# Audio encoder layer: patch projection, recurrent network, gated low-rank expert feed-forward

A Trainium2 kernel in raw Bass, and a series of changes to it. Each change is traced through the code, then its result is given.

The kernel is written with explicit semaphores, one instruction stream per engine, and splits time into chunks so that 128 partitions hold chunk and batch pairs. `GROUPS` groups of `G` = 4 steps pass through patch transposes, a projection with ReLU, batch statistics on the vector engine, and a layer norm whose powers gpsimd computes. The recurrence runs all chunks side by side after `WARM` = 20 warm-up steps, with tensor, vector and scalar alternating through `pre0`, `pre1`, `state0` and `state1`. A comparison of chunk boundaries then decides whether a sequential redo is needed. The last phase pipelines the output projection, second layer norm, gates and expert layers per group, and sync stores `o_sb` behind `out_ready` while the vector engine waits on `stored` before it reuses that buffer.

## The inputs

The reference program's inputs, by name, type and shape:

~~~text
x: float32 [8, 750, 23]
L0_tok_W: float32 [128, 115]
L0_tok_b: float32 [128]
L0_tok_gamma: float32 [128]
L0_tok_beta: float32 [128]
L0_attn_W_ih: float32 [256, 128]
L0_attn_W_hh: float32 [256, 256]
L0_attn_b_ih: float32 [256]
L0_attn_b_hh: float32 [256]
L0_attn_W_out: float32 [128, 256]
L0_attn_b_out: float32 [128]
L0_ffn_gate_w: float32 [4, 128]
L0_ffn_thr_w: float32 [1, 128]
L0_ffn_fc1_w: float32 [4, 128, 128]
L0_ffn_lora_A: float32 [4, 128, 16]
L0_ffn_lora_B: float32 [4, 16, 128]
L0_ffn_fc2_w: float32 [4, 128, 128]
~~~

## The kernel

This version passes the check below.

~~~python
from contextlib import ExitStack
import concourse.bass as bass
from concourse import mybir
ALU = mybir.AluOpType
ACT = mybir.ActivationFunctionType
AX_X = mybir.AxisListType.X
F32 = mybir.dt.float32
I32 = mybir.dt.int32
P = 128
EPS = 1e-5
def audio_tower(nc, x, tok_w, tok_b, tok_gamma, tok_beta, w_ih, w_hh, b_ih, b_hh, w_out, b_out,
                gate_w, thr_w, fc1_w, lora_a, lora_b, fc2_w, out):
    B, T, D = x.shape
    FEAT, PATCH = tok_w.shape
    CONTEXT = PATCH // D
    HID = w_hh.shape[0]
    KH = HID // P
    E, R = lora_a.shape[0], lora_a.shape[2]
    L = T - CONTEXT + 1
    CHUNKS = P // B
    G = 4
    STEPS = -(-L // (CHUNKS * G)) * G
    GROUPS = STEPS // G
    WARM = 20
    LAST = L - (CHUNKS - 1) * STEPS
    W = G * P
    XW = (G + CONTEXT - 1) * D
    ER = 32
    FULL = LAST // G
    CUT = LAST % G
    TOL = 2.0 ** -20
    assert KH == 2 and FEAT == P and E * ER == P and GROUPS % 2 == 0 and WARM % G == 0
    assert FULL % 2 == 0 and 0 < CUT < G and LAST > 0 and WARM // G == GROUPS // 2 - 1
    COLS = (CHUNKS - 1) * B
    with ExitStack() as ctx:
        def sb(name, shape, dt=F32):
            return ctx.enter_context(nc.sbuf_tensor(name, shape, dt))
        def sem(name):
            return ctx.enter_context(nc.semaphore(name))
        ident = sb("ident", [P, P])
        tokw_raw = sb("tokw_raw", [P, PATCH])
        vec_raw = sb("vec_raw", [8, P])
        wih_raw = sb("wih_raw", [P, KH, P])
        whh_raw = sb("whh_raw", [P, KH, HID])
        wout_raw = sb("wout_raw", [P, HID])
        fc1_raw = sb("fc1_raw", [P, E, P])
        fc2_raw = sb("fc2_raw", [P, E, P])
        gate_raw = sb("gate_raw", [ER, P])
        lorab_raw = sb("lorab_raw", [E * R, P])
        lora_a_sb = sb("lora_a_sb", [P, E, ER])
        tokw_t = sb("tokw_t", [PATCH, P])
        vecs = sb("vecs", [P, 8])
        bias_h = sb("bias_h", [P, KH])
        wih_t = sb("wih_t", [P, KH * P])
        whh_t = sb("whh_t", [P, KH * KH * P])
        wout_t = sb("wout_t", [P, KH * P])
        fc1_t = sb("fc1_t", [P, E * P])
        fc2_t = sb("fc2_t", [P, E * P])
        gate_t = sb("gate_t", [P, ER])
        lorab_t = sb("lorab_t", [P, E, ER])
        adapt = sb("adapt", [P, P])
        x_sb = sb("x_sb", [P, (STEPS + CONTEXT - 1) * D])
        x_piece = sb("x_piece", [P, 2, XW])
        patch_t = sb("patch_t", [PATCH, 2, W])
        y_sb = sb("y_sb", [P, GROUPS * W])
        bn_st = sb("bn_st", [P, GROUPS + 1, 6])
        bn_mv = sb("bn_mv", [P, 2])
        bn_tmp = sb("bn_tmp", [P, 2])
        bn_ab = sb("bn_ab", [P, 3])
        half_neg = sb("half_neg", [P, G])
        hb = sb("hb", [P, 2, W])
        ln_st = sb("ln_st", [P, 2, G, 6])
        ln_mv = sb("ln_mv", [P, 2, G, 2])
        ln_ve = sb("ln_ve", [P, 2, G])
        ln_rs = sb("ln_rs", [P, 2, G])
        z_sb = sb("z_sb", [P, 2, W])
        h_tok = sb("h_tok", [P, GROUPS * W])
        a_in = sb("a_in", [P, GROUPS * W])
        state = sb("state", [P, KH, STEPS + 1, P])
        h_feat = sb("h_feat", [P, W])
        z_feat = sb("z_feat", [P, W])
        logit_f = sb("logit_f", [P, P])
        g_in = sb("g_in", [P, G, E + 1])
        g_exp = sb("g_exp", [P, G, E + 1])
        g_max = sb("g_max", [P, G])
        g_den = sb("g_den", [P, 2, G])
        g_inv = sb("g_inv", [P, 2, G])
        g_p = sb("g_p", [P, G, E])
        g_w = sb("g_w", [P, G, E])
        g_wr = sb("g_wr", [P, G, E])
        g_sum = sb("g_sum", [P, G])
        g_sum1 = sb("g_sum1", [P, G])
        g_ws = sb("g_ws", [P, G])
        w_wide = sb("w_wide", [P, G, E, ER])
        w_feat = sb("w_feat", [P, W])
        hidden = sb("hidden", [P, E, W])
        low = sb("low", [P, W])
        o_sb = sb("o_sb", [P, W])
        diff = sb("diff", [P, KH, P])
        cmp_col = sb("cmp_col", [P, 4])
        ok_row = sb("ok_row", [1, P])
        ok_f = sb("ok_f", [1, 1])
        ok_i = sb("ok_i", [1, 1], I32)
        bank = [ctx.enter_context(nc.psum_tensor(f"bank{i}", [P, W], F32)) for i in range(8)]
        names = """ident_zero ident_made x_landed x_landed2 w_landed rnn_landed ffn_landed zeroed x_zeroed
            prep_done prep_copied adapt_done
            piece_ready patch_done patch_copied y_done y_ready bn_stats_done bn_step bn_pool
            hb_ready h_done h_kept ln_mv_ready ln_step z_ready z_done a_ready
            pre0 pre1 state0 state1
            diff_done diff_turned cmp_step cmp_turned ok_ready
            redo_pre redo_state redo_carry
            wout_done hf_ready h2_done h2_ready h2_stats mv2_ready ln2_step z2_ready z2_done zf_ready
            gate_sum gate_done logit_ready logit_turned gate_step exp_ready w_ready w_turned wf_ready
            fc1_done hidden_act hidden_dve low_done low_ready mix_done out_ready stored"""
        S = {n: sem(n) for n in names.split()}
        def wait_apart(eng, name, value):
            eng.wait_ge(S[name], value)
            eng.nop(nofuse=True)
        rb = [[bank[0], bank[1]], [bank[2], bank[3]]]
        block = ctx.enter_context(nc.Block())
        prep = [
            [(tokw_raw[:, :], P, PATCH), (vec_raw[:, :], 8, P)],
            [(wih_raw[:, m, :], P, P) for m in range(KH)],
            [(whh_raw[:, m, k * P:(k + 1) * P], P, P) for m in range(KH) for k in range(KH)],
            [(wout_raw[:, k * P:(k + 1) * P], P, P) for k in range(KH)]
            + [(gate_raw[:, :], ER, P), (lorab_raw[:, :], E * R, P)],
            [(fc1_raw[:, e, :], P, P) for e in range(E)],
            [(fc2_raw[:, e, :], P, P) for e in range(E)],
        ]
        PREP_LOADS = [("w_landed", 7), ("rnn_landed", 2), ("rnn_landed", 2), ("ffn_landed", 7),
                      ("ffn_landed", 7), ("ffn_landed", 7)]
        N_PREP = len(prep)
        @block.sync
        def _(sp):
            rows = STEPS + CONTEXT - 1
            early = (2 * G + CONTEXT - 1) * D
            def x_rows(a, b):
                sp.dma_start(x_sb[0:COLS, a:b], bass.AP(tensor=x.tensor, offset=a,
                             ap=[[STEPS * D, CHUNKS - 1], [T * D, B], [1, b - a]]))\
                    .then_inc(S["x_landed" if a == 0 else "x_landed2"], 16)
            x_rows(0, early)
            sp.dma_start(tokw_raw[:, :], tok_w).then_inc(S["w_landed"], 16)
            for r, v in ((0, tok_b), (1, tok_gamma), (2, tok_beta), (3, b_out)):
                sp.dma_start(vec_raw[r:r + 1, :], v.rearrange("(a d) -> a d", a=1)).then_inc(S["w_landed"], 16)
            sp.wait_ge(S["x_zeroed"], 1)
            sp.dma_start(x_sb[COLS:P, 0:(LAST + CONTEXT - 1) * D],
                         bass.AP(tensor=x.tensor, offset=(CHUNKS - 1) * STEPS * D,
                                 ap=[[T * D, B], [1, (LAST + CONTEXT - 1) * D]])).then_inc(S["x_landed"], 16)
            x_rows(early, rows * D)
            sp.dma_start(fc1_raw[:, :, :], fc1_w.rearrange("e h i -> h e i")).then_inc(S["ffn_landed"], 16)
            sp.dma_start(fc2_raw[:, :, :], fc2_w.rearrange("e d o -> d e o")).then_inc(S["ffn_landed"], 16)
            sp.wait_ge(S["zeroed"], 1)
            sp.dma_start(lora_a_sb[:, :, 0:R], lora_a.rearrange("e h r -> h e r")).then_inc(S["ffn_landed"], 16)
            sp.dma_start(lorab_raw[:, :], lora_b.rearrange("e r o -> (e r) o")).then_inc(S["ffn_landed"], 16)
            def store(c0, n_chunks, g, steps):
                sp.dma_start(
                    bass.AP(tensor=out.tensor, offset=(c0 * STEPS + G * g) * P,
                            ap=[[STEPS * P, n_chunks], [L * P, B], [1, steps * P]]),
                    o_sb[c0 * B:(c0 + n_chunks) * B, 0:steps * P]).then_inc(S["stored"], 16)
            with sp.Fori(0, FULL) as g:
                sp.wait_ge(S["out_ready"], g + 1)
                store(0, CHUNKS, g, G)
            sp.wait_ge(S["out_ready"], FULL + 1)
            store(0, CHUNKS - 1, FULL, G)
            store(CHUNKS - 1, 1, FULL, CUT)
            with sp.Fori(FULL + 1, GROUPS) as g:
                sp.wait_ge(S["out_ready"], g + 1)
                store(0, CHUNKS - 1, g, G)
            sp.wait_ge(S["stored"], 16 * (GROUPS + 1))
        @block.gpsimd
        def _(pool):
            nc.gpsimd.memset(ident[:, :], 0.0).then_inc(S["ident_zero"], 1)
            pool.wait_ge(S["ident_zero"], 1)
            nc.gpsimd.affine_select(out=ident[:, :], in_=ident[:, :], compare_op=ALU.not_equal, fill=1.0,
                                    base=0, pattern=[[-1, P]], channel_multiplier=1).then_inc(S["ident_made"], 1)
            nc.gpsimd.memset(half_neg[:, :], -0.5)
            pool.wait_ge(S["x_landed"], 32)
            def piece(g, half):
                nc.gpsimd.tensor_copy(x_piece[:, half, :], x_sb[:, bass.ds(g * (G * D), XW)])\
                    .then_inc(S["piece_ready"], 1)
            piece(0, 0)
            piece(1, 1)
            pool.wait_ge(S["x_landed2"], 16)
            with pool.Fori(1, GROUPS // 2) as p:
                for half in range(2):
                    pool.wait_ge(S["patch_done"], 2 * p + (half - 1))
                    piece(2 * p + half, half)
            pool.wait_ge(S["bn_step"], 1)
            nc.gpsimd.tensor_scalar(bn_tmp[:, 0:1], bn_mv[:, 1:2], EPS, None, ALU.add).then_inc(S["bn_pool"], 1)
            pool.wait_ge(S["bn_pool"], 1)
            nc.gpsimd.tensor_tensor(bn_tmp[:, 1:2], bn_tmp[:, 0:1], half_neg[:, 0:1], ALU.pow)\
                .then_inc(S["bn_pool"], 1)
            with pool.Fori(0, GROUPS // 2) as q:
                gp = (q + GROUPS // 4) % (GROUPS // 2)
                for half in range(2):
                    wait_apart(pool, "ln_mv_ready", 2 * q + half + 1)
                    nc.gpsimd.tensor_scalar(ln_ve[:, half, :], ln_mv[:, half, :, 1], EPS, None, ALU.add)\
                        .then_inc(S["ln_step"], 1)
                    pool.wait_ge(S["ln_step"], 4 * q + 2 * half + 1)
                    nc.gpsimd.tensor_tensor(ln_rs[:, half, :], ln_ve[:, half, :], half_neg[:, :], ALU.pow)\
                        .then_inc(S["ln_step"], 1)
            with pool.Fori(0, GROUPS) as g:
                wait_apart(pool, "mv2_ready", g + 1)
                nc.gpsimd.tensor_scalar(ln_ve[:, 0, :], ln_mv[:, 0, :, 1], EPS, None, ALU.add)\
                    .then_inc(S["ln2_step"], 1)
                pool.wait_ge(S["ln2_step"], 2 * g + 1)
                nc.gpsimd.tensor_tensor(ln_rs[:, 0, :], ln_ve[:, 0, :], half_neg[:, :], ALU.pow)\
                    .then_inc(S["ln2_step"], 1)
                pool.wait_ge(S["gate_step"], 10 * g + 10)
                wait_apart(pool, "w_turned", g)
                for j in range(G):
                    last = nc.gpsimd.tensor_scalar(
                        w_wide[:, j, :, :], g_wr[:, j, :].unsqueeze(2).to_broadcast([P, E, ER]),
                        g_ws[:, j:j + 1], None, ALU.mult)
                last.then_inc(S["w_ready"], 1)
        @block.scalar
        def _(act):
            for r, v in ((4, b_ih), (6, b_hh)):
                act.dma_start(vec_raw[r:r + 2, :], v.rearrange("(m h) -> m h", m=KH))\
                    .then_inc(S["w_landed"], 16)
            act.dma_start(wih_raw[:, :, :], w_ih.rearrange("(m h) i -> h m i", m=KH)).then_inc(S["rnn_landed"], 16)
            act.dma_start(whh_raw[:, :, :], w_hh.rearrange("(m h) i -> h m i", m=KH)).then_inc(S["rnn_landed"], 16)
            act.dma_start(wout_raw[:, :], w_out).then_inc(S["ffn_landed"], 16)
            act.wait_ge(S["zeroed"], 1)
            act.dma_start(gate_raw[0:E, :], gate_w).then_inc(S["ffn_landed"], 16)
            act.dma_start(gate_raw[E:E + 1, :], thr_w).then_inc(S["ffn_landed"], 16)
            def copied(dst, src):
                return nc.scalar.activation(dst, src, ACT.Copy)
            act.wait_ge(S["prep_done"], 1)
            copied(tokw_t[:, :], bank[0][0:PATCH, 0:P])
            copied(vecs[:, :], bank[0][:, P:P + 8]).then_inc(S["prep_copied"], 1)
            act.wait_ge(S["prep_copied"], 1)
            with act.Fori(0, GROUPS // 2) as p:
                for half in range(2):
                    act.wait_ge(S["y_done"], 2 * p + half + 1)
                    nc.scalar.activation(y_sb[:, bass.ds((2 * p + half) * W, W)], bank[6 + half][:, :],
                                         ACT.Relu, bias=vecs[:, 0:1]).then_inc(S["y_ready"], 1)
            act.wait_ge(S["prep_done"], 2)
            copied(wih_t[:, :], bank[1][:, 0:KH * P]).then_inc(S["prep_copied"], 1)
            act.wait_ge(S["prep_done"], 3)
            copied(whh_t[:, :], bank[2][:, :]).then_inc(S["prep_copied"], 1)
            act.wait_ge(S["prep_done"], 4)
            copied(wout_t[:, :], bank[3][:, 0:KH * P])
            copied(gate_t[:, :], bank[3][:, 2 * P:2 * P + ER])
            act.wait_ge(S["zeroed"], 1)
            copied(lorab_t[:, :, 0:R], bank[3][:, 3 * P:3 * P + E * R].rearrange("p (e r) -> p e r", e=E))\
                .then_inc(S["prep_copied"], 1)
            act.wait_ge(S["prep_done"], 5)
            copied(fc1_t[:, :], bank[4][:, :]).then_inc(S["prep_copied"], 1)
            act.wait_ge(S["prep_done"], 6)
            copied(fc2_t[:, :], bank[5][:, :]).then_inc(S["prep_copied"], 1)
            act.wait_ge(S["prep_done"], 7)
            copied(adapt[:, :], bank[6][:, 0:P]).then_inc(S["adapt_done"], 1)
            def bn_apply(g, half):
                nc.scalar.activation(hb[:, half, :], y_sb[:, bass.ds(g * W, W)], ACT.Identity,
                                     bias=bn_ab[:, 2:3], scale=bn_ab[:, 0:1]).then_inc(S["hb_ready"], 1)
            act.wait_ge(S["bn_step"], 4)
            def ln1_a(q, half, again):
                gp = (q + GROUPS // 4) % (GROUPS // 2)
                if again:
                    act.wait_ge(S["h_done"], 2 * q + half - 1)
                bn_apply(2 * gp + half, half)
            def ln1_b(q, half):
                gp = (q + GROUPS // 4) % (GROUPS // 2)
                act.wait_ge(S["z_done"], 2 * q + half + 1)
                copied(a_in[:, bass.ds((2 * gp + half) * W, W)], bank[6 + half][:, :]).then_inc(S["a_ready"], 1)
            def relu1(n, slot, a, src0, src1):
                act.wait_ge(S["pre1"], n + 1)
                nc.scalar.activation(state[:, 1, slot, a:a + src1], rb[1][src0][:, 0:src1], ACT.Relu,
                                     bias=bias_h[:, 1:2]).then_inc(S["state1"], 1)
            ln1_a(0, 0, False)
            ln1_a(0, 1, False)
            ln1_b(0, 0)
            ln1_b(0, 1)
            with act.Fori(0, WARM // G) as i:
                ln1_a(i + 1, 0, True)
                relu1(G * i, 1, B, 0, COLS)
                ln1_a(i + 1, 1, True)
                relu1(G * i + 1, 0, B, 1, COLS)
                relu1(G * i + 2, 1, B, 0, COLS)
                ln1_b(i + 1, 0)
                relu1(G * i + 3, 0, B, 1, COLS)
                ln1_b(i + 1, 1)
            with act.Fori(0, GROUPS) as g:
                for j in range(G):
                    relu1(WARM + G * g + j, bass.ds(G * g + j + 1, 1), 0, j % 2, P)
            def stage1(g):
                act.wait_ge(S["wout_done"], g + 1)
                act.wait_ge(S["h2_done"], g)
                nc.scalar.activation(h_feat[:, :], bank[0][:, :], ACT.Identity, bias=vecs[:, 3:4])\
                    .then_inc(S["hf_ready"], 1)
            def stage1b(g):
                act.wait_ge(S["z2_done"], g + 1)
                act.wait_ge(S["fc1_done"], E * g)
                copied(z_feat[:, :], bank[2][:, :]).then_inc(S["zf_ready"], 1)
            def stage2(g, more):
                act.wait_ge(S["gate_done"], g + 1)
                copied(logit_f[:, :], bank[3][:, 0:P]).then_inc(S["logit_ready"], 1)
                act.wait_ge(S["fc1_done"], E * g + 1)
                act.wait_ge(S["low_done"], g)
                nc.scalar.activation(hidden[:, 0, :], bank[4][:, :], ACT.Relu).then_inc(S["hidden_act"], 1)
                if more:
                    stage1(g + 1)
                act.wait_ge(S["gate_step"], 10 * g + 3)
                nc.scalar.activation(g_exp[:, :, :], g_in[:, :, :], ACT.Exp).then_inc(S["exp_ready"], 1)
                act.wait_ge(S["fc1_done"], E * g + 3)
                nc.scalar.activation(hidden[:, 2, :], bank[4][:, :], ACT.Relu).then_inc(S["hidden_act"], 1)
                act.wait_ge(S["fc1_done"], E * g + 4)
                nc.scalar.activation(hidden[:, 3, :], bank[5][:, :], ACT.Relu).then_inc(S["hidden_act"], 1)
                act.wait_ge(S["w_turned"], g + 1)
                act.wait_ge(S["low_ready"], g)
                copied(w_feat[:, :], bank[3][:, :]).then_inc(S["wf_ready"], 1)
                if more:
                    stage1b(g + 1)
            stage1(0)
            stage1b(0)
            with act.Fori(0, GROUPS - 1) as g:
                stage2(g, True)
            stage2(GROUPS - 1, False)
        @block.vector
        def _(dve):
            tail_cols = (LAST + CONTEXT - 1) * D
            nc.vector.memset(x_sb[96:P, tail_cols:], 0.0).then_inc(S["x_zeroed"], 1)
            nc.vector.memset(gate_raw[:, :], 0.0)
            nc.vector.memset(lora_a_sb[:, :, :], 0.0)
            nc.vector.memset(state[:, :, 0:2, :], 0.0)
            nc.vector.memset(lorab_t[:, :, :], 0.0).then_inc(S["zeroed"], 1)
            def patch_copy(g, half, again):
                dve.wait_ge(S["patch_done"], g + 1)
                if again:
                    dve.wait_ge(S["y_done"], g - 1)
                nc.vector.tensor_copy(patch_t[:, half, :], bank[4 + half][0:PATCH, :])\
                    .then_inc(S["patch_copied"], 1)
            def stats(g, kind):
                wait_apart(dve, "y_ready", g + 1)
                if kind == "full":
                    nc.vector.bn_stats(bn_st[:, bass.ds(g, 1), :], y_sb[:, bass.ds(g * W, W)])\
                        .then_inc(S["bn_stats_done"], 1)
                elif kind == "short":
                    v = y_sb[:, bass.ds(g * W, W)].rearrange("p (j c) -> p j c", j=G)
                    nc.vector.bn_stats(bn_st[:, bass.ds(g, 1), :], v[:, :, 0:COLS])\
                        .then_inc(S["bn_stats_done"], 1)
                else:
                    v = y_sb[:, g * W:(g + 1) * W].rearrange("p (j c) -> p j c", j=G)
                    nc.vector.bn_stats(bn_st[:, g, :], y_sb[:, g * W:g * W + CUT * P])
                    nc.vector.bn_stats(bn_st[:, GROUPS, :], v[:, CUT:G, 0:COLS]).then_inc(S["bn_stats_done"], 1)
            patch_copy(0, 0, False)
            patch_copy(1, 1, False)
            stats(0, "full")
            with dve.Fori(1, FULL // 2) as p:
                patch_copy(2 * p, 0, True)
                stats(2 * p - 1, "full")
                patch_copy(2 * p + 1, 1, True)
                stats(2 * p, "full")
            patch_copy(FULL, 0, True)
            stats(FULL - 1, "full")
            patch_copy(FULL + 1, 1, True)
            stats(FULL, "cut")
            with dve.Fori(FULL // 2 + 1, GROUPS // 2) as p:
                patch_copy(2 * p, 0, True)
                stats(2 * p - 1, "short")
                patch_copy(2 * p + 1, 1, True)
                stats(2 * p, "short")
            stats(GROUPS - 1, "short")
            dve.wait_ge(S["bn_stats_done"], GROUPS)
            nc.vector.bn_aggr(bn_mv[:, :], bn_st[:, :, :]).then_inc(S["bn_step"], 1)
            dve.wait_ge(S["prep_copied"], 1)
            nc.vector.tensor_tensor(bias_h[:, :], vecs[:, 4:6], vecs[:, 6:8], ALU.add)
            dve.wait_ge(S["bn_pool"], 2)
            nc.vector.tensor_tensor(bn_ab[:, 0:1], vecs[:, 1:2], bn_tmp[:, 1:2], ALU.mult).then_inc(S["bn_step"], 1)
            dve.wait_ge(S["bn_step"], 2)
            nc.vector.tensor_tensor(bn_ab[:, 1:2], bn_mv[:, 0:1], bn_ab[:, 0:1], ALU.mult).then_inc(S["bn_step"], 1)
            dve.wait_ge(S["bn_step"], 3)
            nc.vector.tensor_tensor(bn_ab[:, 2:3], vecs[:, 2:3], bn_ab[:, 1:2], ALU.subtract)\
                .then_inc(S["bn_step"], 1)
            def ln1_stats(q, half):
                gp = (q + GROUPS // 4) % (GROUPS // 2)
                dve.wait_ge(S["h_done"], 2 * q + half + 1)
                for j in range(G):
                    nc.vector.bn_stats(ln_st[:, half, j, :], bank[4 + half][:, j * P:(j + 1) * P])
                nc.vector.tensor_copy(h_tok[:, bass.ds((2 * gp + half) * W, W)], bank[4 + half][:, :])\
                    .then_inc(S["h_kept"], 1)
                wait_apart(dve, "h_kept", 2 * q + half + 1)
                for j in range(G):
                    last = nc.vector.bn_aggr(ln_mv[:, half, j, :], ln_st[:, half, j, :])
                last.then_inc(S["ln_mv_ready"], 1)
            def ln1_norm(q, half, again):
                gp = (q + GROUPS // 4) % (GROUPS // 2)
                dve.wait_ge(S["ln_step"], 4 * q + 2 * half + 2)
                if again:
                    dve.wait_ge(S["z_done"], 2 * q + half - 1)
                for j in range(G):
                    last = nc.vector.tensor_scalar(
                        z_sb[:, half, j * P:(j + 1) * P],
                        h_tok[:, bass.ds((2 * gp + half) * W + j * P, P)],
                        ln_mv[:, half, j, 0:1], ln_rs[:, half, j:j + 1], ALU.subtract, ALU.mult)
                last.then_inc(S["z_ready"], 1)
            def relu0(n, slot, a, parity, cols):
                dve.wait_ge(S["pre0"], n + 1)
                nc.vector.tensor_scalar(state[:, 0, slot, a:a + cols], rb[0][parity][:, 0:cols],
                                        bias_h[:, 0:1], 0.0, ALU.add, ALU.max).then_inc(S["state0"], 1)
            ln1_stats(0, 0)
            ln1_stats(0, 1)
            ln1_norm(0, 0, False)
            ln1_norm(0, 1, False)
            with dve.Fori(0, WARM // G) as i:
                relu0(G * i, 1, B, 0, COLS)
                ln1_stats(i + 1, 0)
                relu0(G * i + 1, 0, B, 1, COLS)
                ln1_stats(i + 1, 1)
                relu0(G * i + 2, 1, B, 0, COLS)
                ln1_norm(i + 1, 0, True)
                relu0(G * i + 3, 0, B, 1, COLS)
                ln1_norm(i + 1, 1, True)
            with dve.Fori(0, GROUPS) as g:
                for j in range(G):
                    relu0(WARM + G * g + j, bass.ds(G * g + j + 1, 1), 0, j % 2, P)
            dve.wait_ge(S["state0"], WARM + STEPS)
            dve.wait_ge(S["state1"], WARM + STEPS)
            nc.vector.tensor_tensor(diff[:, :, 0:COLS], state[:, :, 0, B:P], state[:, :, STEPS, 0:COLS],
                                    ALU.subtract).then_inc(S["diff_done"], 1)
            dve.wait_ge(S["diff_turned"], 1)
            turned = [bank[i][0:COLS, 0:KH * P] for i in (4, 5)]
            nc.vector.tensor_reduce(cmp_col[0:COLS, 0:1], turned[0], AX_X, ALU.max)
            nc.vector.tensor_reduce(cmp_col[0:COLS, 1:2], turned[0], AX_X, ALU.min)
            nc.vector.tensor_reduce(cmp_col[0:COLS, 2:3], turned[1], AX_X, ALU.max).then_inc(S["cmp_step"], 1)
            dve.wait_ge(S["cmp_step"], 1)
            nc.vector.scalar_tensor_tensor(cmp_col[0:COLS, 3:4], cmp_col[0:COLS, 1:2], -1.0,
                                           cmp_col[0:COLS, 0:1], ALU.mult, ALU.max).then_inc(S["cmp_step"], 1)
            dve.wait_ge(S["cmp_step"], 2)
            nc.vector.scalar_tensor_tensor(diff[0:COLS, 0, 0:1], cmp_col[0:COLS, 2:3], TOL,
                                           cmp_col[0:COLS, 3:4], ALU.mult, ALU.is_ge).then_inc(S["cmp_step"], 1)
            dve.wait_ge(S["cmp_turned"], 1)
            nc.vector.tensor_reduce(ok_f[:, :], bank[6][0:1, 0:COLS], AX_X, ALU.min).then_inc(S["cmp_step"], 1)
            dve.wait_ge(S["cmp_step"], 4)
            nc.vector.tensor_copy(ok_i[:, :], ok_f[:, :]).then_inc(S["ok_ready"], 1)
            dve.wait_ge(S["ok_ready"], 1)
            ok = dve.value_load(ok_i[0:1, 0:1], min_val=0, max_val=1)
            with dve.If(ok == 0):
                def redo_step(n, s, col):
                    dve.wait_ge(S["redo_pre"], n + 1)
                    for m in range(KH):
                        last = nc.vector.tensor_scalar(
                            state[:, m, bass.ds(s + 1, 1), bass.ds(col, B)], bank[m][:, 0:B],
                            bias_h[:, m:m + 1], 0.0, ALU.add, ALU.max)
                    last.then_inc(S["redo_state"], 1)
                with dve.Fori(0, CHUNKS - 1) as c:
                    with dve.Fori(0, STEPS) as s:
                        redo_step(c * STEPS + s, s, c * B)
                    dve.wait_ge(S["redo_state"], (c + 1) * STEPS)
                    nc.vector.tensor_copy(state[:, :, 0, bass.ds(c * B + B, B)],
                                          state[:, :, STEPS, bass.ds(c * B, B)]).then_inc(S["redo_carry"], 1)
                with dve.Fori(0, STEPS) as s:
                    redo_step((CHUNKS - 1) * STEPS + s, s, COLS)
            dve.end_ifs()
            def stage1(g):
                dve.wait_ge(S["h2_done"], g + 1)
                nc.vector.tensor_tensor(h_tok[:, bass.ds(g * W, W)], bank[1][:, :],
                                        h_tok[:, bass.ds(g * W, W)], ALU.add).then_inc(S["h2_ready"], 1)
                wait_apart(dve, "h2_ready", g + 1)
                for j in range(G):
                    last = nc.vector.bn_stats(ln_st[:, 0, j, :], h_tok[:, bass.ds(g * W + j * P, P)])
                last.then_inc(S["h2_stats"], 1)
                wait_apart(dve, "h2_stats", g + 1)
                for j in range(G):
                    last = nc.vector.bn_aggr(ln_mv[:, 0, j, :], ln_st[:, 0, j, :])
                last.then_inc(S["mv2_ready"], 1)
            def stage1b(g):
                dve.wait_ge(S["ln2_step"], 2 * g + 2)
                dve.wait_ge(S["z2_done"], g)
                for j in range(G):
                    last = nc.vector.tensor_scalar(
                        z_sb[:, 0, j * P:(j + 1) * P], h_tok[:, bass.ds(g * W + j * P, P)],
                        ln_mv[:, 0, j, 0:1], ln_rs[:, 0, j:j + 1], ALU.subtract, ALU.mult)
                last.then_inc(S["z2_ready"], 1)
            def bc(v, n):
                return v.unsqueeze(2).to_broadcast([P, G, n])
            def gates(g):
                k = 10 * g
                def step(n, instr):
                    instr.then_inc(S["gate_step"], 1)
                    dve.wait_ge(S["gate_step"], k + n)
                dve.wait_ge(S["logit_turned"], g + 1)
                lg = bank[3][:, P:2 * P].rearrange("p (j c) -> p j c", j=G)
                step(1, nc.vector.tensor_reduce(g_max[:, :], lg[:, :, 0:E], AX_X, ALU.max))
                step(2, nc.vector.tensor_tensor(g_in[:, :, 0:E], lg[:, :, 0:E], bc(g_max[:, :], E), ALU.subtract))
                nc.vector.tensor_scalar(g_in[:, :, E], lg[:, :, E], -1.0, None, ALU.mult).then_inc(S["gate_step"], 1)
            def gates_b(g):
                k = 10 * g
                def step(n, instr):
                    instr.then_inc(S["gate_step"], 1)
                    dve.wait_ge(S["gate_step"], k + n)
                dve.wait_ge(S["exp_ready"], g + 1)
                nc.vector.tensor_reduce(g_den[:, 0, :], g_exp[:, :, 0:E], AX_X, ALU.add)
                step(4, nc.vector.tensor_scalar(g_den[:, 1, :], g_exp[:, :, E], float(E), float(E),
                                                ALU.mult, ALU.add))
                step(5, nc.vector.reciprocal(g_inv[:, :, :], g_den[:, :, :]))
                step(6, nc.vector.tensor_tensor(g_p[:, :, :], g_exp[:, :, 0:E], bc(g_inv[:, 0, :], E), ALU.mult))
                step(7, nc.vector.tensor_tensor(g_w[:, :, :], g_p[:, :, :], bc(g_inv[:, 1, :], E), ALU.subtract))
                step(8, nc.vector.tensor_scalar(g_wr[:, :, :], g_w[:, :, :], 0.0, None, ALU.max))
                nc.vector.tensor_reduce(g_sum[:, :], g_wr[:, :, :], AX_X, ALU.add).then_inc(S["gate_sum"], 1)
                dve.wait_ge(S["gate_sum"], 2 * g + 1)
                nc.vector.scalar_tensor_tensor(g_sum1[:, :], g_sum[:, :], 0.0, g_sum[:, :],
                                               ALU.is_equal, ALU.add).then_inc(S["gate_sum"], 1)
                dve.wait_ge(S["gate_sum"], 2 * g + 2)
                nc.vector.reciprocal(g_ws[:, :], g_sum1[:, :]).then_inc(S["gate_step"], 2)
            def stage2(g, more, stores):
                gates(g)
                dve.wait_ge(S["fc1_done"], E * g + 2)
                dve.wait_ge(S["low_done"], g)
                nc.vector.tensor_scalar(hidden[:, 1, :], bank[5][:, :], 0.0, None, ALU.max)\
                    .then_inc(S["hidden_dve"], 1)
                gates_b(g)
                if more:
                    stage1(g + 1)
                    stage1b(g + 1)
                dve.wait_ge(S["wf_ready"], g + 1)
                dve.wait_ge(S["low_done"], g + 1)
                dve.wait_ge(S["mix_done"], g)
                nc.vector.tensor_tensor(low[:, :], bank[6][:, :], w_feat[:, :], ALU.mult).then_inc(S["low_ready"], 1)
                dve.wait_ge(S["mix_done"], g + 1)
                dve.wait_ge(S["stored"], 16 * (g + stores))
                nc.vector.tensor_tensor(o_sb[:, :], bank[7][:, :], h_tok[:, bass.ds(g * W, W)], ALU.add)\
                    .then_inc(S["out_ready"], 1)
            stage1(0)
            stage1b(0)
            with dve.Fori(0, FULL + 1) as g:
                stage2(g, True, 0)
            with dve.Fori(FULL + 1, GROUPS - 1) as g:
                stage2(g, True, 1)
            stage2(GROUPS - 1, False, 1)
        @block.tensor
        def _(pe):
            def turn(b, n):
                name, loads = PREP_LOADS[n]
                pe.wait_ge(S[name], 16 * loads)
                for i, (src, rows, cols) in enumerate(prep[n]):
                    last = nc.tensor.transpose(bank[b][0:cols, i * P:i * P + rows], src, ident[0:rows, 0:rows])
                last.then_inc(S["prep_done"], 1)
            pe.wait_ge(S["ident_made"], 1)
            turn(0, 0)
            def patches(g, half, again):
                pe.wait_ge(S["piece_ready"], g + 1)
                if again:
                    pe.wait_ge(S["patch_copied"], g - 1)
                for j in range(G):
                    last = nc.tensor.transpose(bank[4 + half][0:PATCH, j * P:(j + 1) * P],
                                               x_piece[:, half, j * D:j * D + PATCH], ident[:, :])
                last.then_inc(S["patch_done"], 1)
            def tdnn(g, half, again):
                pe.wait_ge(S["patch_copied"], g + 1)
                if again:
                    pe.wait_ge(S["y_ready"], g - 1)
                nc.tensor.matmul(bank[6 + half][:, :], tokw_t[:, :], patch_t[:, half, :], start=True, stop=True)\
                    .then_inc(S["y_done"], 1)
            patches(0, 0, False)
            patches(1, 1, False)
            pe.wait_ge(S["prep_copied"], 1)
            tdnn(0, 0, False)
            patches(2, 0, True)
            tdnn(1, 1, False)
            patches(3, 1, True)
            tdnn(2, 0, True)
            with pe.Fori(2, GROUPS // 2) as p:
                patches(2 * p, 0, True)
                tdnn(2 * p - 1, 1, True)
                patches(2 * p + 1, 1, True)
                tdnn(2 * p, 0, True)
            tdnn(GROUPS - 1, 1, True)
            for n in range(1, N_PREP):
                if n == 4:
                    pe.wait_ge(S["patch_copied"], GROUPS)
                turn(n, n)
            pe.wait_ge(S["prep_copied"], N_PREP)
            pe.wait_ge(S["y_ready"], GROUPS)
            for e in range(E):
                last = nc.tensor.matmul(bank[6][ER * e:ER * (e + 1), 0:P], lorab_t[:, e, :],
                                        fc2_t[:, e * P:(e + 1) * P], start=True, stop=True)
            last.then_inc(S["prep_done"], 1)
            pe.wait_ge(S["adapt_done"], 1)
            def ln1_turn(q, half, again):
                pe.wait_ge(S["hb_ready"], 2 * q + half + 1)
                if again:
                    pe.wait_ge(S["h_kept"], 2 * q + half - 1)
                for j in range(G):
                    last = nc.tensor.transpose(bank[4 + half][:, j * P:(j + 1) * P],
                                               hb[:, half, j * P:(j + 1) * P], ident[:, :])
                last.then_inc(S["h_done"], 1)
            def ln1_back(q, half, again):
                pe.wait_ge(S["z_ready"], 2 * q + half + 1)
                if again:
                    pe.wait_ge(S["a_ready"], 2 * q + half - 1)
                for j in range(G):
                    last = nc.tensor.transpose(bank[6 + half][:, j * P:(j + 1) * P],
                                               z_sb[:, half, j * P:(j + 1) * P], ident[:, :])
                last.then_inc(S["z_done"], 1)
            def project(parity, col, cols):
                for m in range(KH):
                    nc.tensor.matmul(rb[m][parity][:, 0:cols], wih_t[:, m * P:(m + 1) * P],
                                     a_in[:, bass.ds(col, cols)], start=True, stop=False)
            def recur(n, parity, rhs, cols):
                for k in range(KH):
                    pe.wait_ge(S["state0" if k == 0 else "state1"], n)
                    for m in range(KH):
                        mm = nc.tensor.matmul(rb[m][parity][:, 0:cols], whh_t[:, (m * KH + k) * P:(m * KH + k + 1) * P],
                                              rhs(k), start=False, stop=(k == KH - 1))
                        if k == KH - 1:
                            mm.then_inc(S["pre0" if m == 0 else "pre1"], 1)
            ln1_turn(0, 0, False)
            ln1_turn(0, 1, False)
            ln1_back(0, 0, False)
            ln1_back(0, 1, False)
            pe.wait_ge(S["a_ready"], 2)
            WARM_COL = (STEPS - WARM) * P
            project(0, WARM_COL, COLS)
            pe.wait_ge(S["zeroed"], 1)
            with pe.Fori(0, WARM // G - 1) as i:
                for j in range(G):
                    recur(G * i + j, j % 2, lambda k: state[:, k, j % 2, B:P], COLS)
                    if j == G - 1:
                        pe.wait_ge(S["a_ready"], i + 3)
                    project((j + 1) % 2, WARM_COL + (G * i + j + 1) * P, COLS)
                    (ln1_turn if j < 2 else ln1_back)(i + 1, j % 2, True)
            i = WARM // G - 1
            for j in range(G):
                recur(G * i + j, j % 2, lambda k: state[:, k, j % 2, B:P], COLS)
                if j < G - 1:
                    project((j + 1) % 2, WARM_COL + (G * i + j + 1) * P, COLS)
                (ln1_turn if j < 2 else ln1_back)(i + 1, j % 2, True)
            project(0, 0, P)
            def main_steps(g, more):
                for j in range(G):
                    recur(WARM + G * g + j, j % 2, lambda k: state[:, k, bass.ds(G * g + j, 1), :], P)
                    if j < G - 1 or more:
                        if j == G - 1:
                            pe.wait_ge(S["a_ready"], GROUPS)
                        project((j + 1) % 2, (G * g + j + 1) * P, P)
            with pe.Fori(0, GROUPS - 1) as g:
                main_steps(g, True)
            main_steps(GROUPS - 1, False)
            pe.wait_ge(S["diff_done"], 1)
            for k in range(KH):
                nc.tensor.transpose(bank[4][0:COLS, k * P:(k + 1) * P], diff[:, k, 0:COLS], ident[:, :])
                last = nc.tensor.transpose(bank[5][0:COLS, k * P:(k + 1) * P], state[:, k, STEPS, 0:COLS],
                                           ident[:, :])
            last.then_inc(S["diff_turned"], 1)
            pe.wait_ge(S["cmp_step"], 3)
            nc.tensor.transpose(bank[6][0:1, 0:COLS], diff[0:COLS, 0, 0:1], ident[0:COLS, 0:COLS])\
                .then_inc(S["cmp_turned"], 1)
            pe.wait_ge(S["ok_ready"], 1)
            ok = pe.value_load(ok_i[0:1, 0:1], min_val=0, max_val=1)
            with pe.If(ok == 0):
                def redo_step(n, s, col):
                    pe.wait_ge(S["redo_state"], n)
                    for m in range(KH):
                        nc.tensor.matmul(bank[m][:, 0:B], wih_t[:, m * P:(m + 1) * P],
                                         a_in[:, bass.ds(s * P + col, B)], start=True, stop=False)
                        for k in range(KH):
                            last = nc.tensor.matmul(
                                bank[m][:, 0:B], whh_t[:, (m * KH + k) * P:(m * KH + k + 1) * P],
                                state[:, k, bass.ds(s, 1), bass.ds(col, B)], start=False, stop=(k == KH - 1))
                    last.then_inc(S["redo_pre"], 1)
                with pe.Fori(0, CHUNKS - 1) as c:
                    wait_apart(pe, "redo_carry", c)
                    with pe.Fori(0, STEPS) as s:
                        redo_step(c * STEPS + s, s, c * B)
                pe.wait_ge(S["redo_carry"], CHUNKS - 1)
                with pe.Fori(0, STEPS) as s:
                    redo_step((CHUNKS - 1) * STEPS + s, s, COLS)
                pe.wait_ge(S["redo_state"], CHUNKS * STEPS)
            pe.end_ifs()
            def w_out_sum(g):
                pe.wait_ge(S["hf_ready"], g)
                for k in range(KH):
                    mm = nc.tensor.matmul(bank[0][:, :], wout_t[:, k * P:(k + 1) * P],
                                          state[:, k, bass.ds(G * g + 1, G), :], start=(k == 0), stop=(k == KH - 1))
                mm.then_inc(S["wout_done"], 1)
            def turn4(dst, src, wait, value, done):
                pe.wait_ge(S[wait], value)
                for j in range(G):
                    last = nc.tensor.transpose(dst[:, j * P:(j + 1) * P], src(j), ident[:, :])
                last.then_inc(S[done], 1)
            def h_turn(g):
                pe.wait_ge(S["h2_ready"], g)
                turn4(bank[1], lambda j: h_feat[:, j * P:(j + 1) * P], "hf_ready", g + 1, "h2_done")
            def z_turn(g):
                pe.wait_ge(S["zf_ready"], g)
                turn4(bank[2], lambda j: z_sb[:, 0, j * P:(j + 1) * P], "z2_ready", g + 1, "z2_done")
            def fc1(g, e):
                if e == 2:
                    pe.wait_ge(S["hidden_act"], 3 * g + 1)
                elif e == 3:
                    pe.wait_ge(S["hidden_dve"], g + 1)
                elif e == 0:
                    pe.wait_ge(S["hidden_act"], 3 * g)
                nc.tensor.matmul(bank[4 + e % 2][:, :], fc1_t[:, e * P:(e + 1) * P], z_feat[:, :],
                                 start=True, stop=True).then_inc(S["fc1_done"], 1)
            def stage2(g, more):
                pe.wait_ge(S["zf_ready"], g + 1)
                pe.wait_ge(S["wf_ready"], g)
                for j in range(G):
                    last = nc.tensor.matmul(bank[3][ER * j:ER * (j + 1), 0:P], gate_t[:, :],
                                            z_feat[:, j * P:(j + 1) * P], start=True, stop=True)
                last.then_inc(S["gate_done"], 1)
                fc1(g, 0)
                pe.wait_ge(S["logit_ready"], g + 1)
                nc.tensor.transpose(bank[3][:, P:2 * P], logit_f[:, :], ident[:, :]).then_inc(S["logit_turned"], 1)
                fc1(g, 1)
                if more:
                    w_out_sum(g + 1)
                fc1(g, 2)
                if more:
                    h_turn(g + 1)
                fc1(g, 3)
                turn4(bank[3], lambda j: w_wide[:, j, :, :], "w_ready", g + 1, "w_turned")
                pe.wait_ge(S["hidden_act"], 3 * g + 3)
                pe.wait_ge(S["hidden_dve"], g + 1)
                pe.wait_ge(S["low_ready"], g)
                for e in range(E):
                    last = nc.tensor.matmul(bank[6][ER * e:ER * (e + 1), :], lora_a_sb[:, e, :], hidden[:, e, :],
                                            start=True, stop=True)
                last.then_inc(S["low_done"], 1)
                if more:
                    z_turn(g + 1)
                pe.wait_ge(S["low_ready"], g + 1)
                pe.wait_ge(S["out_ready"], g)
                for j in range(G):
                    last = nc.tensor.matmul(bank[7][:, j * P:(j + 1) * P], low[:, j * P:(j + 1) * P], adapt[:, :],
                                            start=True, stop=True)
                last.then_inc(S["mix_done"], 1)
            w_out_sum(0)
            h_turn(0)
            z_turn(0)
            with pe.Fori(0, GROUPS - 1) as g:
                stage2(g, True)
            stage2(GROUPS - 1, False)
_INS = ['x', 'L0_tok_W', 'L0_tok_b', 'L0_tok_gamma', 'L0_tok_beta', 'L0_attn_W_ih', 'L0_attn_W_hh',
        'L0_attn_b_ih', 'L0_attn_b_hh', 'L0_attn_W_out', 'L0_attn_b_out', 'L0_ffn_gate_w', 'L0_ffn_thr_w',
        'L0_ffn_fc1_w', 'L0_ffn_lora_A', 'L0_ffn_lora_B', 'L0_ffn_fc2_w']
def kernel(**inputs):
    import numpy as _np
    import concourse.bacc as _bacc
    from concourse import mybir as _mybir
    from concourse.bass_utils import run_bass_kernel_spmd as _run
    nc = _bacc.Bacc("TRN2", target_bir_lowering=False, num_devices=1)
    arrays, args = {}, []
    for name in _INS:
        a = _np.ascontiguousarray(inputs[name])
        arrays[f"in_{name}_dram"] = a
        args.append(nc.dram_tensor(f"in_{name}_dram", a.shape, _mybir.dt.from_np(a.dtype), kind="ExternalInput").ap())
    B, T, D = inputs['x'].shape
    O, F = inputs['L0_tok_W'].shape
    out = nc.dram_tensor("out_dram", (B, T - F // D + 1, O), _mybir.dt.float32, kind="ExternalOutput").ap()
    audio_tower(nc, *args, out)
    r = _run(nc, [arrays], core_ids=[0])
    return r.results[0]["out_dram"]
~~~

## The check

Each version is built for the chip and then run in the instruction-level simulator with its race detector on. The run must end, and the outputs must be finite and agree with the reference within bounds. A version can fail by a data race (a PSUM bank conflict among them), a semaphore race, a deadlock, NaN or inf, wrong values, a read of memory that it has not written, or a refusal by the build. The simulator fills memory that was never written with NaN and refuses most reads of bytes that still belong to an earlier tile.

## Change 1, to the kernel above

~~~diff
--- before.py
+++ after.py
@@ -102,7 +102,7 @@
         ok_f = sb("ok_f", [1, 1])
         ok_i = sb("ok_i", [1, 1], I32)
         bank = [ctx.enter_context(nc.psum_tensor(f"bank{i}", [P, W], F32)) for i in range(8)]
-        names = """ident_zero ident_made x_landed x_landed2 w_landed rnn_landed ffn_landed zeroed x_zeroed
+        names = """ident_made x_landed x_landed2 w_landed rnn_landed ffn_landed zeroed x_zeroed
             prep_done prep_copied adapt_done
             piece_ready patch_done patch_copied y_done y_ready bn_stats_done bn_step bn_pool
             hb_ready h_done h_kept ln_mv_ready ln_step z_ready z_done a_ready
@@ -115,7 +115,7 @@
         S = {n: sem(n) for n in names.split()}
         def wait_apart(eng, name, value):
             eng.wait_ge(S[name], value)
-            eng.nop(nofuse=True)
+            eng.wait_ge(S["ident_made"], 1)
         rb = [[bank[0], bank[1]], [bank[2], bank[3]]]
         block = ctx.enter_context(nc.Block())
         prep = [
@@ -127,7 +127,7 @@
             [(fc1_raw[:, e, :], P, P) for e in range(E)],
             [(fc2_raw[:, e, :], P, P) for e in range(E)],
         ]
-        PREP_LOADS = [("w_landed", 7), ("rnn_landed", 2), ("rnn_landed", 2), ("ffn_landed", 7),
+        PREP_LOADS = [("w_landed", 6), ("rnn_landed", 2), ("rnn_landed", 2), ("ffn_landed", 7),
                       ("ffn_landed", 7), ("ffn_landed", 7)]
         N_PREP = len(prep)
         @block.sync
@@ -149,7 +149,6 @@
             x_rows(early, rows * D)
             sp.dma_start(fc1_raw[:, :, :], fc1_w.rearrange("e h i -> h e i")).then_inc(S["ffn_landed"], 16)
             sp.dma_start(fc2_raw[:, :, :], fc2_w.rearrange("e d o -> d e o")).then_inc(S["ffn_landed"], 16)
-            sp.wait_ge(S["zeroed"], 1)
             sp.dma_start(lora_a_sb[:, :, 0:R], lora_a.rearrange("e h r -> h e r")).then_inc(S["ffn_landed"], 16)
             sp.dma_start(lorab_raw[:, :], lora_b.rearrange("e r o -> (e r) o")).then_inc(S["ffn_landed"], 16)
             def store(c0, n_chunks, g, steps):
@@ -169,8 +168,8 @@
             sp.wait_ge(S["stored"], 16 * (GROUPS + 1))
         @block.gpsimd
         def _(pool):
-            nc.gpsimd.memset(ident[:, :], 0.0).then_inc(S["ident_zero"], 1)
-            pool.wait_ge(S["ident_zero"], 1)
+            nc.gpsimd.memset(ident[:, :], 0.0).then_inc(S["zeroed"], 1)
+            pool.wait_ge(S["zeroed"], 1)
             nc.gpsimd.affine_select(out=ident[:, :], in_=ident[:, :], compare_op=ALU.not_equal, fill=1.0,
                                     base=0, pattern=[[-1, P]], channel_multiplier=1).then_inc(S["ident_made"], 1)
             nc.gpsimd.memset(half_neg[:, :], -0.5)
@@ -221,7 +220,7 @@
             act.dma_start(wih_raw[:, :, :], w_ih.rearrange("(m h) i -> h m i", m=KH)).then_inc(S["rnn_landed"], 16)
             act.dma_start(whh_raw[:, :, :], w_hh.rearrange("(m h) i -> h m i", m=KH)).then_inc(S["rnn_landed"], 16)
             act.dma_start(wout_raw[:, :], w_out).then_inc(S["ffn_landed"], 16)
-            act.wait_ge(S["zeroed"], 1)
+            act.wait_ge(S["zeroed"], 2)
             act.dma_start(gate_raw[0:E, :], gate_w).then_inc(S["ffn_landed"], 16)
             act.dma_start(gate_raw[E:E + 1, :], thr_w).then_inc(S["ffn_landed"], 16)
             def copied(dst, src):
@@ -242,7 +241,7 @@
             act.wait_ge(S["prep_done"], 4)
             copied(wout_t[:, :], bank[3][:, 0:KH * P])
             copied(gate_t[:, :], bank[3][:, 2 * P:2 * P + ER])
-            act.wait_ge(S["zeroed"], 1)
+            act.wait_ge(S["zeroed"], 2)
             copied(lorab_t[:, :, 0:R], bank[3][:, 3 * P:3 * P + E * R].rearrange("p (e r) -> p e r", e=E))\
                 .then_inc(S["prep_copied"], 1)
             act.wait_ge(S["prep_done"], 5)
@@ -504,7 +503,7 @@
                                                ALU.is_equal, ALU.add).then_inc(S["gate_sum"], 1)
                 dve.wait_ge(S["gate_sum"], 2 * g + 2)
                 nc.vector.reciprocal(g_ws[:, :], g_sum1[:, :]).then_inc(S["gate_step"], 2)
-            def stage2(g, more, stores):
+            def stage2(g, more):
                 gates(g)
                 dve.wait_ge(S["fc1_done"], E * g + 2)
                 dve.wait_ge(S["low_done"], g)
@@ -519,16 +518,14 @@
                 dve.wait_ge(S["mix_done"], g)
                 nc.vector.tensor_tensor(low[:, :], bank[6][:, :], w_feat[:, :], ALU.mult).then_inc(S["low_ready"], 1)
                 dve.wait_ge(S["mix_done"], g + 1)
-                dve.wait_ge(S["stored"], 16 * (g + stores))
+                dve.wait_ge(S["stored"], 16 * g)
                 nc.vector.tensor_tensor(o_sb[:, :], bank[7][:, :], h_tok[:, bass.ds(g * W, W)], ALU.add)\
                     .then_inc(S["out_ready"], 1)
             stage1(0)
             stage1b(0)
-            with dve.Fori(0, FULL + 1) as g:
-                stage2(g, True, 0)
-            with dve.Fori(FULL + 1, GROUPS - 1) as g:
-                stage2(g, True, 1)
-            stage2(GROUPS - 1, False, 1)
+            with dve.Fori(0, GROUPS - 1) as g:
+                stage2(g, True)
+            stage2(GROUPS - 1, False)
         @block.tensor
         def _(pe):
             def turn(b, n):
@@ -613,7 +610,7 @@
             pe.wait_ge(S["a_ready"], 2)
             WARM_COL = (STEPS - WARM) * P
             project(0, WARM_COL, COLS)
-            pe.wait_ge(S["zeroed"], 1)
+            pe.wait_ge(S["zeroed"], 2)
             with pe.Fori(0, WARM // G - 1) as i:
                 for j in range(G):
                     recur(G * i + j, j % 2, lambda k: state[:, k, j % 2, B:P], COLS)
~~~

The change drops `ident_zero` for `zeroed`, replaces the nop in `wait_apart` with a wait on `ident_made`, lowers the `w_landed` load count, removes sync's `zeroed` wait and merges the vector engine's store-aware loops. Two things are to be checked: whether six loads' worth of `w_landed` covers every load into `tokw_raw` and `vec_raw`, and whether the memset of `lora_a_sb` is ordered before its load.

`w_landed` collects seven loads: `tokw_raw` and four rows of `vec_raw` from sync, and `b_ih` and `b_hh` from scalar, 7 x 16 = 112. `turn(0, 0)` now waits for 96, so one load can still be writing what it transposes. `lora_a_sb` is cleared by the vector engine's third memset, while sync's last wait ahead of the load is `x_zeroed`, which the first memset raises. Neither place holds.

A third place is met before them. `zeroed` now has two increments, from gpsimd's memset of `ident` and from the vector engine's fifth memset, of `lorab_t`. Neither engine waits for the other before its increment. `pool.wait_ge(S["zeroed"], 1)` is meant for the `ident` memset, yet the vector engine's increment satisfies it equally.

Both increments end memsets at the heads of their streams, with no wait ahead. The two faults above show only when DMA data moves, and the `stored` wait, one store short after group `FULL`, belongs to the last phase. So the wait before `affine_select` no longer proves that `ident` was cleared.

Verdict: it fails with a semaphore race.

Result: the version failed with a semaphore race.

~~~text
SemaphoreRace: DVE (I-474) increments semaphore 106:zeroed from 1 to 2 and is not ordered after Pool (I-109)'s wait for it >= 1, which can be met by Pool (I-105) (incremented it to 1) and also by this update: on hardware the wait may pass after either.
~~~

## Change 2, to the kernel above

~~~diff
--- before.py
+++ after.py
@@ -504,7 +504,7 @@
                                                ALU.is_equal, ALU.add).then_inc(S["gate_sum"], 1)
                 dve.wait_ge(S["gate_sum"], 2 * g + 2)
                 nc.vector.reciprocal(g_ws[:, :], g_sum1[:, :]).then_inc(S["gate_step"], 2)
-            def stage2(g, more, stores):
+            def stage2(g, more):
                 gates(g)
                 dve.wait_ge(S["fc1_done"], E * g + 2)
                 dve.wait_ge(S["low_done"], g)
@@ -519,16 +519,14 @@
                 dve.wait_ge(S["mix_done"], g)
                 nc.vector.tensor_tensor(low[:, :], bank[6][:, :], w_feat[:, :], ALU.mult).then_inc(S["low_ready"], 1)
                 dve.wait_ge(S["mix_done"], g + 1)
-                dve.wait_ge(S["stored"], 16 * (g + stores))
+                dve.wait_ge(S["stored"], 16 * g)
                 nc.vector.tensor_tensor(o_sb[:, :], bank[7][:, :], h_tok[:, bass.ds(g * W, W)], ALU.add)\
                     .then_inc(S["out_ready"], 1)
             stage1(0)
             stage1b(0)
-            with dve.Fori(0, FULL + 1) as g:
-                stage2(g, True, 0)
-            with dve.Fori(FULL + 1, GROUPS - 1) as g:
-                stage2(g, True, 1)
-            stage2(GROUPS - 1, False, 1)
+            with dve.Fori(0, GROUPS - 1) as g:
+                stage2(g, True)
+            stage2(GROUPS - 1, False)
         @block.tensor
         def _(pe):
             def turn(b, n):
~~~

The change removes the `stores` argument of the vector engine's `stage2`, waits for `stored` at 16 * g in every group, and merges its two loops into one. Two things are to be checked: whether that wait covers every store still reading `o_sb` in groups after `FULL`, and whether `out_ready` still counts one increment per group for sync's stores.

Each store adds 16 to `stored`. Sync issues one store for every group except `FULL`, which takes two, `store(0, CHUNKS - 1, FULL, G)` and `store(CHUNKS - 1, 1, FULL, CUT)`. The asserts give `GROUPS` = 12, so there are 13 stores. Up to g = `FULL`, g stores precede the wait and 16 * g counts them all. At g = `FULL` + 1, `FULL` + 2 stores have been issued, but the wait asks for 16 * (`FULL` + 1).

Both stores of group `FULL` are then in flight on one semaphore. The Trainium skill's DMA page says that completion is not FIFO per issuing engine and that two such DMAs mix their counts. The wait can therefore pass on either store while the other still reads its partitions of `o_sb`, and `tensor_tensor` overwrites all 128.

`out_ready` rises once per `stage2`: 11 trips and one call after the loop make 12, and sync waits for 1 to 12. That place holds, so the break is the missing 16 on `stored`.

Verdict: it fails with a semaphore race.

Result: the version failed with a semaphore race.

~~~text
SemaphoreRace: DVE (I-1895) waits for semaphore $166 stored >= 112, which can be met by SP (I-84) (incremented it to 112) and also by SP (I-85) (incremented it to 128): on hardware the wait may pass after either.
~~~

## Change 3, to the kernel above

~~~diff
--- before.py
+++ after.py
@@ -199,7 +199,7 @@
                     pool.wait_ge(S["ln_step"], 4 * q + 2 * half + 1)
                     nc.gpsimd.tensor_tensor(ln_rs[:, half, :], ln_ve[:, half, :], half_neg[:, :], ALU.pow)\
                         .then_inc(S["ln_step"], 1)
-            with pool.Fori(0, GROUPS) as g:
+            def stage_pool(g):
                 wait_apart(pool, "mv2_ready", g + 1)
                 nc.gpsimd.tensor_scalar(ln_ve[:, 0, :], ln_mv[:, 0, :, 1], EPS, None, ALU.add)\
                     .then_inc(S["ln2_step"], 1)
@@ -207,12 +207,16 @@
                 nc.gpsimd.tensor_tensor(ln_rs[:, 0, :], ln_ve[:, 0, :], half_neg[:, :], ALU.pow)\
                     .then_inc(S["ln2_step"], 1)
                 pool.wait_ge(S["gate_step"], 10 * g + 10)
-                wait_apart(pool, "w_turned", g)
+                if not isinstance(g, int):
+                    wait_apart(pool, "w_turned", g)
                 for j in range(G):
                     last = nc.gpsimd.tensor_scalar(
                         w_wide[:, j, :, :], g_wr[:, j, :].unsqueeze(2).to_broadcast([P, E, ER]),
                         g_ws[:, j:j + 1], None, ALU.mult)
                 last.then_inc(S["w_ready"], 1)
+            stage_pool(0)
+            with pool.Fori(1, GROUPS) as g:
+                stage_pool(g)
         @block.scalar
         def _(act):
             for r, v in ((4, b_ih), (6, b_hh)):
~~~

The change moves the body of gpsimd's last loop into `stage_pool`, runs group 0 ahead of the loop, and leaves out its `wait_apart` on `w_turned`. Two things are to be checked: whether nothing earlier still reads `w_wide` when group 0 writes it, and whether the `gate_step` wait, with no nop after it, orders all four `tensor_scalar` reads of `g_wr` and `g_ws`.

`w_wide` is read by the tensor engine's `turn4(bank[3], lambda j: w_wide[:, j, :, :], "w_ready", g + 1, "w_turned")`. That read waits for `w_ready`, which rises only with gpsimd's `last.then_inc(S["w_ready"], 1)`. While group 0 writes, `w_ready` is 0, so no transpose of `w_wide` is running. The wait left out asked for a count of 0, which holds from the start. In `pool.Fori(1, GROUPS)` the variable g is a run-time value, not a Python int, so all 11 trips keep `wait_apart(pool, "w_turned", g)`.

`gate_step` gains 10 per group: three in `gates`, five from the steps numbered 4 to 8, and 2 from the reciprocal that writes `g_ws`. `g_wr` is written at step 8, which the vector engine awaits before going on. A count of 10 in group 0 therefore follows both writes.

The wait stands ahead of the first `tensor_scalar`. The Trainium skill's TensorE page makes GPSIMD strict FIFO on each Q7 core, so the other three start behind it. All four read finished values.

Verdict: it passes the check.

Result: the version passed the check.

## Change 4, to the kernel above

~~~diff
--- before.py
+++ after.py
@@ -102,7 +102,7 @@
         ok_f = sb("ok_f", [1, 1])
         ok_i = sb("ok_i", [1, 1], I32)
         bank = [ctx.enter_context(nc.psum_tensor(f"bank{i}", [P, W], F32)) for i in range(8)]
-        names = """ident_zero ident_made x_landed x_landed2 w_landed rnn_landed ffn_landed zeroed x_zeroed
+        names = """ident_made x_landed x_landed2 w_landed rnn_landed ffn_landed zeroed x_zeroed
             prep_done prep_copied adapt_done
             piece_ready patch_done patch_copied y_done y_ready bn_stats_done bn_step bn_pool
             hb_ready h_done h_kept ln_mv_ready ln_step z_ready z_done a_ready
@@ -169,8 +169,8 @@
             sp.wait_ge(S["stored"], 16 * (GROUPS + 1))
         @block.gpsimd
         def _(pool):
-            nc.gpsimd.memset(ident[:, :], 0.0).then_inc(S["ident_zero"], 1)
-            pool.wait_ge(S["ident_zero"], 1)
+            nc.gpsimd.memset(ident[:, :], 0.0).then_inc(S["zeroed"], 1)
+            pool.wait_ge(S["zeroed"], 1)
             nc.gpsimd.affine_select(out=ident[:, :], in_=ident[:, :], compare_op=ALU.not_equal, fill=1.0,
                                     base=0, pattern=[[-1, P]], channel_multiplier=1).then_inc(S["ident_made"], 1)
             nc.gpsimd.memset(half_neg[:, :], -0.5)
@@ -221,7 +221,7 @@
             act.dma_start(wih_raw[:, :, :], w_ih.rearrange("(m h) i -> h m i", m=KH)).then_inc(S["rnn_landed"], 16)
             act.dma_start(whh_raw[:, :, :], w_hh.rearrange("(m h) i -> h m i", m=KH)).then_inc(S["rnn_landed"], 16)
             act.dma_start(wout_raw[:, :], w_out).then_inc(S["ffn_landed"], 16)
-            act.wait_ge(S["zeroed"], 1)
+            act.wait_ge(S["zeroed"], 2)
             act.dma_start(gate_raw[0:E, :], gate_w).then_inc(S["ffn_landed"], 16)
             act.dma_start(gate_raw[E:E + 1, :], thr_w).then_inc(S["ffn_landed"], 16)
             def copied(dst, src):
@@ -242,7 +242,7 @@
             act.wait_ge(S["prep_done"], 4)
             copied(wout_t[:, :], bank[3][:, 0:KH * P])
             copied(gate_t[:, :], bank[3][:, 2 * P:2 * P + ER])
-            act.wait_ge(S["zeroed"], 1)
+            act.wait_ge(S["zeroed"], 2)
             copied(lorab_t[:, :, 0:R], bank[3][:, 3 * P:3 * P + E * R].rearrange("p (e r) -> p e r", e=E))\
                 .then_inc(S["prep_copied"], 1)
             act.wait_ge(S["prep_done"], 5)
@@ -504,7 +504,7 @@
                                                ALU.is_equal, ALU.add).then_inc(S["gate_sum"], 1)
                 dve.wait_ge(S["gate_sum"], 2 * g + 2)
                 nc.vector.reciprocal(g_ws[:, :], g_sum1[:, :]).then_inc(S["gate_step"], 2)
-            def stage2(g, more, stores):
+            def stage2(g, more):
                 gates(g)
                 dve.wait_ge(S["fc1_done"], E * g + 2)
                 dve.wait_ge(S["low_done"], g)
@@ -519,16 +519,14 @@
                 dve.wait_ge(S["mix_done"], g)
                 nc.vector.tensor_tensor(low[:, :], bank[6][:, :], w_feat[:, :], ALU.mult).then_inc(S["low_ready"], 1)
                 dve.wait_ge(S["mix_done"], g + 1)
-                dve.wait_ge(S["stored"], 16 * (g + stores))
+                dve.wait_ge(S["stored"], 16 * g)
                 nc.vector.tensor_tensor(o_sb[:, :], bank[7][:, :], h_tok[:, bass.ds(g * W, W)], ALU.add)\
                     .then_inc(S["out_ready"], 1)
             stage1(0)
             stage1b(0)
-            with dve.Fori(0, FULL + 1) as g:
-                stage2(g, True, 0)
-            with dve.Fori(FULL + 1, GROUPS - 1) as g:
-                stage2(g, True, 1)
-            stage2(GROUPS - 1, False, 1)
+            with dve.Fori(0, GROUPS - 1) as g:
+                stage2(g, True)
+            stage2(GROUPS - 1, False)
         @block.tensor
         def _(pe):
             def turn(b, n):
@@ -613,7 +611,7 @@
             pe.wait_ge(S["a_ready"], 2)
             WARM_COL = (STEPS - WARM) * P
             project(0, WARM_COL, COLS)
-            pe.wait_ge(S["zeroed"], 1)
+            pe.wait_ge(S["zeroed"], 2)
             with pe.Fori(0, WARM // G - 1) as i:
                 for j in range(G):
                     recur(G * i + j, j % 2, lambda k: state[:, k, j % 2, B:P], COLS)
~~~

The change counts the `ident` memset on `zeroed` instead of `ident_zero`, raises the scalar and tensor engines' `zeroed` waits to 2, and merges the vector engine's `stage2` loops with one `stored` wait at 16 * g. Two things are to be checked: whether sync's `zeroed` wait at 1 orders the memset of `lora_a_sb` before its load, and whether the `stored` wait covers every store reading `o_sb`.

`zeroed` now rises twice: after gpsimd's memset of `ident` and after the vector engine's fifth memset, of `lorab_t`. `lora_a_sb` is the third memset. Sync's `sp.wait_ge(S["zeroed"], 1)` is met by gpsimd's increment alone, so it does not order that memset before the load.

The same count fails gpsimd earlier. `pool.wait_ge(S["zeroed"], 1)` is meant for the `ident` memset, but the vector engine's increment satisfies it too, and no line orders that increment against the wait. This is met first because it is the second instruction of gpsimd's stream, while sync first waits for `x_zeroed` and issues four more DMAs. Scalar and tensor, at 2, need both increments and hold.

Group `FULL` has two stores, so at g = `FULL` + 1 there are `FULL` + 2 stores issued and the wait asks for 16 * (`FULL` + 1), one store short. That is a further fault, but `stage2` runs after the recurrence. The break comes at `zeroed`, whose count of 1 no longer says which engine's memset finished.

Verdict: it fails with a semaphore race.

Result: the version failed with a semaphore race.

~~~text
SemaphoreRace: DVE (I-475) increments semaphore 106:zeroed from 1 to 2 and is not ordered after Pool (I-110)'s wait for it >= 1, which can be met by Pool (I-106) (incremented it to 1) and also by this update: on hardware the wait may pass after either.
~~~

## Change 5, to the kernel above

~~~diff
--- before.py
+++ after.py
@@ -169,8 +169,8 @@
             sp.wait_ge(S["stored"], 16 * (GROUPS + 1))
         @block.gpsimd
         def _(pool):
-            nc.gpsimd.memset(ident[:, :], 0.0).then_inc(S["ident_zero"], 1)
-            pool.wait_ge(S["ident_zero"], 1)
+            nc.gpsimd.memset(ident[:, :], 0.0).then_inc(S["zeroed"], 1)
+            pool.wait_ge(S["zeroed"], 1)
             nc.gpsimd.affine_select(out=ident[:, :], in_=ident[:, :], compare_op=ALU.not_equal, fill=1.0,
                                     base=0, pattern=[[-1, P]], channel_multiplier=1).then_inc(S["ident_made"], 1)
             nc.gpsimd.memset(half_neg[:, :], -0.5)
~~~

The change makes gpsimd's memset of `ident` increment `zeroed`, and its following wait use `zeroed`, in place of `ident_zero`. Two things are to be checked: whether gpsimd's wait at 1 implies that its own memset of `ident` has finished, and whether the waits for `zeroed` at 1 on the sync, scalar and tensor engines imply that the vector engine's memsets have finished.

gpsimd's memset of `ident` adds 1 to `zeroed`, and `pool.wait_ge(S["zeroed"], 1)` follows it. The vector engine's memset of `lorab_t` also ends in `.then_inc(S["zeroed"], 1)`. Its five memsets open its stream with no wait ahead of them, and no semaphore orders them against gpsimd's memset or its wait. The count of 1 can thus come from either engine. When it is the vector engine's, gpsimd's wait passes without its own memset being proved finished, and `affine_select` works on `ident` in place.

Sync, scalar and tensor still wait for 1, and gpsimd's increment alone grants it. Sync may then load `lora_a_sb` before the third vector memset clears it, and scalar may load `gate_raw[0:E, :]` before the second does, so zeros can replace loaded weights.

That second fault is reached later. Scalar issues five DMAs ahead of its wait, and sync waits for `x_zeroed` and issues four more. gpsimd's wait is its second instruction, so the order breaks there first.

Verdict: it fails with a semaphore race.

Result: the version failed with a semaphore race.

~~~text
SemaphoreRace: DVE (I-475) increments semaphore 107:zeroed from 1 to 2 and is not ordered after Pool (I-110)'s wait for it >= 1, which can be met by Pool (I-106) (incremented it to 1) and also by this update: on hardware the wait may pass after either.
~~~
